# A change to a kernel

A Trainium2 kernel in raw Bass. Each change is traced through the code before it is run; then its result is given, and at the end why.

## The inputs

From the reference program:

~~~python
kernel_name = 'mk_gnn_preln_d1_gnn_r8_fca230'
_drawn_inputs = setup_inputs
def setup_inputs(seed: int=0):
    np.random.seed(seed)
    _w = jnp.asarray
    def _rec_inputs():
        import jax
        import jax.numpy as jnp
        _gk = jax.random.key(seed)
        x = -0.000202 + 1 * jax.random.normal(jax.random.fold_in(_gk, 1), (6250, 64), jnp.float32)
        _s = jax.random.randint(jax.random.fold_in(_gk, 2), (100000,), 0, 6250, jnp.int32)
        _d = jax.random.randint(jax.random.fold_in(_gk, 3), (100000,), 0, 6250, jnp.int32)
        _loop = jnp.arange(6250, dtype=jnp.int32)
        src = jnp.concatenate([_s, _d, _loop])
        dst = jnp.concatenate([_d, _s, _loop])
        _o = jnp.argsort(dst, stable=True)
        src = src[_o]
        dst = dst[_o]
        edge_attr_64 = -5.16925e-05 + 1.00005 * jax.random.normal(jax.random.fold_in(_gk, 11), (206250, 64), jnp.float32)
        return (x, src, dst, edge_attr_64)
    x, src, dst, edge_attr_64 = _rec_inputs()
    def _L0_gnn_setup():
        import jax, jax.numpy as jnp
        import numpy as np
        N_NODES = 12500
        N_EDGES = 200000
        D = 64
        key = jax.random.key(seed)
        ks = jax.random.split(key, 7)
        x = jax.random.normal(ks[0], (N_NODES, D), dtype=jnp.float32)
        edge_index = jax.random.randint(ks[1], (2, N_EDGES), 0, N_NODES, dtype=jnp.int64)
        edge_attr = jax.random.normal(ks[2], (N_EDGES, D), dtype=jnp.float32)
        s = 1.0 / np.sqrt(D)
        W1 = jax.random.normal(ks[3], (D, D), dtype=jnp.float32) * s
        b1 = jnp.zeros((D,), dtype=jnp.float32)
        W2 = jax.random.normal(ks[4], (D, D), dtype=jnp.float32) * s
        b2 = jnp.zeros((D,), dtype=jnp.float32)
        return {'x': x, 'edge_index': edge_index, 'edge_attr': edge_attr, 'W1': W1, 'b1': b1, 'W2': W2, 'b2': b2}
    _L0_gnn_all = _L0_gnn_setup()
    _L0_gnn_in = {k: v for k, v in _L0_gnn_all.items() if k in ('W1', 'b1', 'W2', 'b2')}
    del _L0_gnn_all
    return {'x': x, 'src': src, 'dst': dst, 'edge_attr_64': edge_attr_64, 'L0_gnn_W1': _L0_gnn_in['W1'], 'L0_gnn_b1': _L0_gnn_in['b1'], 'L0_gnn_W2': _L0_gnn_in['W2'], 'L0_gnn_b2': _L0_gnn_in['b2']}
def setup_inputs(seed=0):
    import zlib
    import numpy as np
    out = dict(_drawn_inputs(seed))
    spreads = {'L0_gnn_b1': (0.0, 0.8), 'L0_gnn_b2': (0.0, 0.8)}
    factors = {}
    for name, (base, spread) in spreads.items():
        noise = np.random.default_rng([zlib.crc32(name.encode()), seed]).standard_normal(out[name].shape)
        drawn = base * np.exp(spread * noise) if base else spread * noise
        out[name] = jnp.asarray(drawn.astype(out[name].dtype))
    for name, factor in factors.items():
        out[name] = (out[name] * factor).astype(out[name].dtype)
    return out
~~~

## The kernel

This version passes the check below. Parts that the changes do not touch are left out, as marked.

~~~python
from contextlib import ExitStack
import numpy as np
import concourse.bass as bass
from concourse import mybir
from concourse.alu_op_type import AluOpType as ALU
ACT = mybir.ActivationFunctionType
F32 = mybir.dt.float32
I32 = mybir.dt.int32
U8 = mybir.dt.uint8
AX_X = mybir.AxisListType.X
P = 128
D = 64
EPS = 1e-5
ROW_BYTES = 4 * D
N_NODES = 6250
N_EDGES = 206250
NODES_PER_PART = -(-N_NODES // P)
NODES_PAD = NODES_PER_PART * P
GROUP = 7
N_GROUPS = NODES_PER_PART // GROUP
assert N_GROUPS * GROUP == NODES_PER_PART
TILES_PER_CHUNK = 13
CHUNK = TILES_PER_CHUNK * P
N_CHUNKS = -(-N_EDGES // CHUNK)
EDGES_PAD = N_CHUNKS * CHUNK
SLOTS = 4
PAIR = 2
PAIRS = SLOTS // PAIR
# ... lines 29 to 33 left out
BLOCK = 64
ENDS = 2
SEGMENT_STEPS = 3
# ... lines 37 to 43 stand in the diff
FIRST_PART_TURN = 2
LOOP_PARTS = TURNS - FIRST_PART_TURN
# ... lines 46 to 55 left out
PE_MAX = 4
# ... lines 57 to 60 left out
CAND = GROUP
ROWS_AT = (28, 16)
ROWS_A_LOAD = 16
ROW_TILES = (TURNS - 1) * PAIRS * sum(ROWS_AT) // P
def row_chunk(k):
    half = -(-P * (k + 1) // sum(ROWS_AT)) - 1
    return half // PAIRS + 1, half % PAIRS * PAIR + (k + 1) % PAIR
ROW_CHUNKS = [row_chunk(k) for k in range(ROW_TILES)]
PE_SPARED = ROW_CHUNKS[2::5]
assert (TURNS - 1, SLOTS - 1) not in ROW_CHUNKS and len(set(ROW_CHUNKS)) == ROW_TILES
assert len(PE_SPARED) % PE_MAX == 0
# ... lines 72 to 80 stand in the diff
SCALE = 2048.0
# ... lines 82 to 88 stand in the diff
    return TILES_PER_CHUNK - pe_tiles(t, u) - row_tiles(t, u)
def pe_before(t, u, i=0):
    return sum(pe_tiles(c // SLOTS, c % SLOTS) for c in range(t * SLOTS + u)) + i
def pool_through(t, u):
    return sum(pool_tiles(k, u) for k in range(t + 1))
# ... lines 94 to 97 left out
    before = [turn for turn, slot in ROW_CHUNKS[:k] if slot == u]
    return before[-1] * SLOTS + u if before else None
def cand_bank(t, u, i):
    return pe_before(t, u, i) % CAND_BANKS
def bank_uses_before(t, u, i):
    before = pe_before(t, u, i)
    return before - CAND_BANKS + 1 if before >= CAND_BANKS else None
# ... lines 105 to 111 stand in the diff
    key_table = nc.dram_tensor("key_table", [P, P * PE_MAX], F16, kind="Internal").ap()
    with ExitStack() as ctx:
        def sb(name, shape, dt=F32):
# ... lines 115 to 124 stand in the diff
        part_out = sb("part_out", [2 * D, PART // 2])
# ... lines 126 to 133 stand in the diff
        root_seen = sb("root_seen", [P, 1])
        part_ends_i = sb("part_ends_i", [P, N_CHUNKS], I32)
# ... lines 136 to 140 left out
        eps_col = sb("eps_col", [P, 1])
        iota_i = sb("iota_i", [P, P], I32)
        iota_p = sb("iota_p", [P, 1], I32)
        iota_f = sb("iota_f", [P, P])
        iota_pf = sb("iota_pf", [P, 1])
        ident = sb("ident", [P, P])
# ... lines 147 to 160 left out
        idx_all = sb("idx_all", [P, N_CHUNKS, TILES_PER_CHUNK], I32)
# ... lines 162 to 170 left out
        msg = parts[:, 0, :, :].rearrange("p d r -> p (d r)").rearrange("p (r d) -> p r d", d=D)
        rows_of = parts.rearrange("p k d r -> p k (d r)").rearrange("p k (r d) -> p k r d", d=D)
        ends = [sb(f"ends{u}", [P, ENDS, D]) for u in range(SLOTS)]
        onehot = [sb(f"onehot{u}", [P, ENDS, WIN]) for u in range(SLOTS)]
        src_k = sb("src_k", [P, P * PE_MAX], I32)
# ... lines 176 to 182 stand in the diff
        key_bias = sb("key_bias", [P, KEY_BLOCKS])
        hot_bias = sb("hot_bias", [P, 1])
        table_hi = sb("table_hi", [P, KEY_BLOCKS, D, CAND], F16)
        table_lo = sb("table_lo", [P, KEY_BLOCKS, D, CAND], F16)
        key_pair = [sb(f"key_pair{h}", [P, PAIR, P * PE_MAX], F16) for h in range(PAIRS)]
        key = [key_pair[u // PAIR][:, u % PAIR, :] for u in range(SLOTS)]
        keyhot = [sb(f"keyhot{i}", [P, KEY_BLOCKS, P * PE_MAX], F16) for i in range(2)]
        quot_k = [keyhot[0][:, 2 * i:2 * i + 2, :].rearrange("p a e -> p (a e)").bitcast(F32) for i in range(2)]
# ... lines 191 to 205 left out
        stray_hot = keyhot[0][:, 0:4, :].rearrange("p a e -> p (a e)")[:, 0:2 * TILES_PER_CHUNK * BLOCK].bitcast(F32) \
            .rearrange("p (r w) -> p r w", w=BLOCK)
        ps_edge = ctx.enter_context(nc.psum_tensor("ps_edge", [P, 2 * BANK], F32))
        ps = [ctx.enter_context(nc.psum_tensor(f"ps{i}", [P, BANK], F32)) for i in range(2)] + \
# ... lines 210 to 219 stand in the diff
        part_ends_made = sem("part_ends_made")
        weights_loaded = sem("weights_loaded")
        consts_made = sem("consts_made")
# ... lines 223 to 229 stand in the diff
        summed_sq = sem("summed_sq")
        std_ready = sem("std_ready")
        h_ready = sem("h_ready")
        h_stored = sem("h_stored")
        turned = sem("turned")
        turned_copied = sem("turned_copied")
        outside_ready = sem("outside_ready")
        outside_counted = sem("outside_counted")
# ... lines 238 to 244 stand in the diff
        table_hi_made = sem("table_hi_made")
        table_made = sem("table_made")
        key_loaded = [sem(f"key_loaded{h}") for h in range(PAIRS)]
# ... lines 248 to 251 left out
        first_idx_loaded = sem("first_idx_loaded")
# ... lines 253 to 257 left out
        gathered = [sem(f"gathered{u}") for u in range(SLOTS)]
# ... lines 259 to 264 left out
        key_bias_made = sem("key_bias_made")
        key_distances = sem("key_distances")
# ... lines 267 to 273 stand in the diff
        g_gathered = sem("g_gathered")
        g_summed = sem("g_summed")
# ... lines 276 to 293 left out
        def slot_rows(t, u):
            shift = 1 - row_tiles(t, u)
            return gath_wide[u][:, shift:shift + TILES_PER_CHUNK, :]
        def gather_rows(rows, idx, tiles, signal, released=None):
            for r in range(tiles):
                if released is not None and r in released:
                    nc.gpsimd.wait_ge(cands_ready, released[r])
                nc.gpsimd.indirect_dma_start(
                    out=rows[:, r, :], out_offset=None, in_=h_table,
                    in_offset=bass.IndirectOffsetOnAxis(ap=idx[:, r:r + 1], axis=0),
                ).then_inc(signal, 16)
        def first(t):
            return isinstance(t, int) and t == 0
# ... lines 307 to 317 left out
        def scatter_ends(u, bank, signal):
            for k in range(ENDS):
                last = nc.tensor.matmul(bank[k * D:(k + 1) * D, :], ends[u][:, k, :], onehot[u][:, k, :],
                                        start=True, stop=True)
            last.then_inc(signal, 1)
        def scatter_strays(bank, signal):
            for r in range(TILES_PER_CHUNK):
                half = slice(r % 2 * D, r % 2 * D + D)
                last = nc.tensor.matmul(bank[half, 0:BLOCK], msg[:, r, :], stray_hot[:, r, :], start=(r < 2),
                                        stop=(r >= TILES_PER_CHUNK - 2))
# ... lines 328 to 337 stand in the diff
            layer_of(agg[:, MARGIN + nodes:MARGIN + nodes + n], n, out, done)
        def layer_of(nodes, n, out, done):
            for half in range(2):
                last = nc.tensor.matmul(out[half * D:(half + 1) * D, :], w1_sb[:, :],
                                        nodes[:, half * (n // 2):(half + 1) * (n // 2)], start=True, stop=True)
            last.then_inc(done, 1)
        def first_relu(out, bank, ready):
            nc.scalar.activation(out, bank, ACT.Relu, bias=b1_sb[:, 0:1]).then_inc(ready, 1)
        def second_layer(z1, out, done):
            for half in range(2):
                rows = slice(half * D, (half + 1) * D)
                last = nc.tensor.matmul(out[rows, :], w2_sb[rows, :], z1[rows, :], start=True, stop=True)
            last.then_inc(done, 1)
        def add_residual(out, x, bank, ready):
            nc.vector.scalar_tensor_tensor(out=out, in0=bank, scalar=b2_sb[:, 0:1], in1=x, op0=ALU.add,
                                           op1=ALU.add).then_inc(ready, 1)
# ... lines 354 to 357 left out
        def end_bank(part, layer):
            start, stop = END_PARTS[part - LOOP_PARTS]
            return ps_cand[2 * (part - LOOP_PARTS) + layer][:, 0:(stop - start) // 2]
        def first_end_layer(part, done):
            first_layer(END_PARTS[part - LOOP_PARTS][0], END_PARTS[part - LOOP_PARTS][1] - END_PARTS[part - LOOP_PARTS][0],
                        end_bank(part, 0), done)
# ... lines 364 to 373 stand in the diff
            for g in range(N_GROUPS):
                sp.wait_ge(h_ready, g + 1)
                sp.dma_start(h_store[:, g, :], h_a[:, group_rows(g), :].rearrange("p b d -> p (b d)")
                             ).then_inc(h_stored, 16)
            sp.wait_ge(keys_made, 1)
            sp.dma_start(key_table, key_h[:, :]).then_inc(keys_stored, 16)
            sp.wait_ge(keys_stored, 16)
            for h in range(1, PAIRS):
                sp.dma_start(key_pair[h][:, :, :].rearrange("p c e -> p (c e)"),
                             key_table[h * PAIR:(h + 1) * PAIR].rearrange("c e -> (c e)").partition_broadcast(P)
                             ).then_inc(key_loaded[h], 16)
# ... lines 385 to 448 left out
            with sp.If(flag > 0):
                with sp.Fori(0, N_CHUNKS) as c:
# ... lines 451 to 453 left out
                    sp.dma_start(edge_pair[0][:, 0:1, :, :], edges_t[:, bass.ds(c, 1), :, :]).then_inc(g_edge_loaded, 16)
                sp.wait_ge(out_stored, 16 * N_PARTS)
                with sp.Fori(0, LOOP_PARTS) as k:
                    sp.dma_start(part_x[:, :], x_t[:, bass.ds(k * (PART // 2), PART // 2)]).then_inc(again_loaded, 16)
                    sp.wait_ge(again_out, k + 1)
                    sp.sem_inc(store_begun, 1)
                    sp.dma_start(out[:, bass.ds(k * (PART // 2), PART // 2)], part_out[:, :]).then_inc(again_stored, 16)
                    sp.wait_ge(again_stored, k * 16 + 16)
                    sp.sem_inc(store_begun, 1)
# ... lines 463 to 467 left out
        def _(pool):
            nc.gpsimd.iota(iota_i[:, :], [[1, P]], base=0, channel_multiplier=0).then_inc(iota_made, 1)
            nc.gpsimd.iota(iota_p[:, :], [[0, 1]], base=0, channel_multiplier=1).then_inc(iota_made, 1)
            nc.gpsimd.iota(key_iota_i[:, :], [[P, KEY_BLOCKS]], base=0, channel_multiplier=1).then_inc(iota_made, 1)
            part_ends = part_ends_i[:, :].rearrange("p (t u) -> p t u", u=SLOTS)
            nc.gpsimd.iota(part_ends[:, :, 0:1], [[PART, TURNS], [0, 1]], base=-PART, channel_multiplier=0
# ... lines 474 to 497 stand in the diff
                pool.wait_ge(summed, t * SLOTS + (u + 1))
                n, m, k = pool_tiles(t, u), pe_tiles(t, u), row_tiles(t, u)
                released = {i * n // m: pe_before(t, u, i) + 1 for i in range(m)}
                if not alone(t, u):
                    gather_rows(slot_rows(t, u)[:, k:, :], idx_all[:, t * SLOTS + u, k:], n, gathered[u], released)
                    return
                early = n - END_LATE
                gather_rows(slot_rows(t, u)[:, m:, :], idx_all[:, t * SLOTS + u, m:], early, gathered[u],
                            {r: count for r, count in released.items() if r < early})
                gather_rows(slot_rows(t, u)[:, END_EARLY:, :], idx_all[:, t * SLOTS + u, END_EARLY:], END_LATE, gathered_late,
# ... lines 508 to 517 stand in the diff
                with pool.Fori(0, N_CHUNKS) as c:
                    pool.wait_ge(g_free, c + 1)
                    pool.wait_ge(g_idx_loaded, c * 16 + 16)
                    pool.sem_inc(slot_taken, 1)
                    gather_rows(gath[0], idx_again, TILES_PER_CHUNK, g_gathered)
# ... lines 523 to 560 stand in the diff
                                     ACT.Copy, scale=SCALE).then_inc(table_hi_made, 1)
                if g == KEYS_BEHIND:
                    spread_keys()
            def zero_odd_half():
                act.wait_ge(ident_made, 1)
                nc.scalar.activation(agg[D:2 * D, :], iota_f[D:2 * D, 0:1].to_broadcast([D, AGG_COLS]), ACT.Copy,
                                     scale=0.0).then_inc(odd_half_zeroed, 1)
            agg_rows = agg[0:D, MARGIN:MARGIN + NODES_PAD].rearrange("d (a p b) -> d a b p", a=N_GROUPS, b=GROUP)
            def copy_turned(g):
                for k, n in enumerate(TURN_ROWS):
                    b = sum(TURN_ROWS[:k])
                    act.wait_ge(turned, g * len(TURN_ROWS) + k + 1)
                    nc.scalar.activation(agg_rows[:, g, b:b + n, :],
                                         ps[turn_bank(g, k)][0:D, 0:n * P].rearrange("d (b p) -> d b p", p=P),
                                         ACT.Copy).then_inc(turned_copied, 1)
            def copy_edges(t, u):
                if u % PAIR == 0 or first(t):
                    act.wait_ge(edge_loaded[u // PAIR], t * 16 + 16)
                nc.scalar.activation(edge_near, edge[u], ACT.Copy).then_inc(edge_copied, 1)
            def key_differences(t, u):
                n = pe_tiles(t, u) * P
                if u % PAIR == 0 or first(t):
                    act.wait_ge(key_loaded[u // PAIR], t * 16 + 16)
                if u >= 2 or not first(t):
                    act.wait_ge(cands_ready, pe_before(*back(t, u, 1)) + CANDS_FREE)
                for a in range(KEY_BLOCKS):
                    last = nc.scalar.activation(keyhot[u % 2][:, a, 0:n], key[u][:, P * PE_MAX - n:], ACT.Abs,
                                                bias=key_bias[:, a:a + 1])
# ... lines 589 to 595 stand in the diff
                key_differences(t, u)
                key_hots(t, u)
# ... lines 598 to 615 stand in the diff
            act.wait_ge(weights_loaded, 16 * WEIGHT_LOADS)
# ... lines 617 to 643 left out
        def _(dve):
            steps = [0]
            def then(ins):
                steps[0] += 1
                ins.then_inc(dve_step, 1)
                dve.wait_ge(dve_step, steps[0])
            nc.vector.memset(ones_col[:, :], 1.0)
            nc.vector.memset(hot_bias[:, :], 1.0 / SCALE)
            nc.vector.memset(eps_col[:, :], EPS).then_inc(consts_made, 1)
            dve.wait_ge(iota_made, 3)
            nc.vector.tensor_copy(key_iota[:, :], key_iota_i[:, :])
            nc.vector.tensor_scalar(key_bias[:, :], key_iota_i[:, :], -1.0, None, ALU.mult).then_inc(key_bias_made, 1)
            nc.vector.tensor_copy(iota_pf[:, :], iota_p[:, :])
# ... lines 657 to 666 stand in the diff
                return nc.vector.tensor_scalar(out, steps_of[1], -ROUND, None, ALU.add)
# ... lines 668 to 680 stand in the diff
                                        ALU.add).then_inc(summed_sq, 1)
            def inverse(half, groups):
                j = slice(groups[0] * GROUP, (groups[-1] + 1) * GROUP)
                dve.wait_ge(std_ready, half + 1)
# ... lines 685 to 695 stand in the diff
                square_sums(g)
            for g in range(N_GROUPS - FIRST_HALF - 1, FIRST_HALF):
                scaled(g)
            inverse(1, range(FIRST_HALF, N_GROUPS))
# ... lines 700 to 737 left out
            def outside_edges():
# ... lines 739 to 750 left out
                then(nc.vector.scalar_tensor_tensor(out=outside_1[:, :], in0=least_room[:, :],
                                                    scalar=0.0, in1=outside_0[:, :],
                                                    op0=ALU.is_lt, op1=ALU.max))
                nc.vector.scalar_tensor_tensor(out=outside[:, :], in0=last_base[:, :],
# ... lines 755 to 761 stand in the diff
            def mask_candidates(t, u, i):
                c = t * SLOTS + u
                mask = cand_mask[:, bass.ds(c * PE_MAX + (PE_MAX - pe_tiles(t, u) + i), 1), :]
                dve.wait_ge(cands_ready, pe_before(t, u, i) + (1 + CANDS_FREE))
                nc.vector.tensor_tensor(picked[i][:, :, :],
                                        ps_cand[cand_bank(t, u, i)][:, 0:D * CAND].rearrange("p (d b) -> p d b", b=CAND),
                                        mask.to_broadcast([P, D, CAND]), ALU.mult).then_inc(masked, 1)
            def add_candidates(t, u, i):
                column = i if alone(t, u) else TILES_PER_CHUNK - pe_tiles(t, u) + i
                dve.wait_ge(masked, pe_before(t, u, i) + 1)
                nc.vector.tensor_reduce(slot_rows(t, u)[:, column, :], picked[i][:, :, :], AX_X, ALU.add).then_inc(selected, 1)
# ... lines 773 to 805 left out
            def part_edges(t, u):
                dve.wait_ge(summed, t * SLOTS + (u + 1 + SLOTS))
                for k in range(ENDS):
                    last = nc.vector.scalar_tensor_tensor(
# ... lines 810 to 836 left out
            def end_products(c, cols, summed_through):
# ... lines 838 to 842 left out
                for k in range(ENDS):
                    last = nc.vector.scalar_tensor_tensor(
# ... lines 845 to 847 left out
                last.then_inc(parted, 1)
            def window_base(t, u):
                return dve.value_load(base_i[0:1, bass.ds(t * SLOTS + u, 1)], min_val=0, max_val=N_NODES - 1)
            def accumulate(t, u, base=None, scattered_through=0, behind=False):
# ... lines 852 to 857 left out
                nc.vector.tensor_tensor(agg[:, window], agg[:, window],
                                        scatter_window(t, u), ALU.add).then_inc(accumulated, 1)
            def chunk(t, u, since=2, between=None, late=(6, 5)):
                if u == 0:
                    candidate_masks(t)
                if u % 2:
                    for n in late:
# ... lines 865 to 887 stand in the diff
                    window_places(FAR_CHUNKS)
# ... lines 889 to 928 left out
            with dve.If(flag > 0):
# ... lines 930 to 947 left out
                with dve.Fori(0, N_CHUNKS) as c:
# ... lines 949 to 956 left out
                    with dve.Fori(0, N_BLOCKS) as b:
                        done = c * N_BLOCKS + b
                        dve.wait_ge(g_step, done + c + 8)
                        nc.vector.tensor_tensor(stray_hot, iota_grid(BLOCK),
                                                stray_rel[:, :].unsqueeze(2).to_broadcast([P, TILES_PER_CHUNK, BLOCK]),
                                                ALU.is_equal).then_inc(g_onehot, 1)
                        dve.wait_ge(g_onehot, done + 1)
                        nc.vector.tensor_scalar(stray_rel[:, :], stray_rel[:, :], -float(BLOCK), None,
                                                ALU.add).then_inc(g_step, 1)
                        dve.wait_ge(g_scattered, done + 1)
                        block = bass.ds(b * BLOCK + MARGIN, BLOCK)
                        nc.vector.tensor_tensor(agg[:, block], agg[:, block], ps[0][:, 0:BLOCK], ALU.add).then_inc(g_accumulated, 1)
                        dve.wait_ge(g_accumulated, done + 1)
                with dve.Fori(0, LOOP_PARTS) as k:
                    nc.vector.tensor_copy(again_nodes, agg[:, bass.ds(k * PART + MARGIN, PART)]).then_inc(again_copied, 1)
# ... lines 972 to 976 left out
                dve.wait_ge(again_layer2, LAST + 1)
# ... lines 978 to 986 stand in the diff
                    for i in range(n):
                        last = nc.tensor.transpose(ps[turn_bank(g, k)][0:D, i * P:(i + 1) * P],
                                                   h_a[:, g * GROUP + sum(TURN_ROWS[:k]) + i, :], ident[:, :])
                    last.then_inc(turned, 1)
            def first_candidates():
# ... lines 992 to 1001 stand in the diff
                        if a == KEY_BLOCKS - 1:
                            last.then_inc(cands_ready, 1)
            def candidates(t, u):
                c = t * SLOTS + u
                pe.wait_ge(act_hots, c + 1)
                for i in range(pe_tiles(t, u)):
                    bank = ps_cand[cand_bank(t, u, i)]
# ... lines 1009 to 1011 left out
                    for a in range(KEY_BLOCKS):
                        for half in (table_hi, table_lo):
                            last = nc.tensor.matmul(bank[:, 0:D * CAND], keyhot[u % 2][:, a, i * P:(i + 1) * P],
# ... lines 1015 to 1017 left out
                    last.then_inc(cands_ready, 1)
            def scatter_rows(c, cols, done):
                u = c % SLOTS
                bank = scatter_window(c // SLOTS, u)
                pe.wait_ge(parted, done)
                for r in range(cols.start, cols.stop):
                    for k in range(ENDS):
                        last = nc.tensor.matmul(bank[k * D:(k + 1) * D, :], rows_of[:, k, r, :], onehot[u][:, k, :],
                                                start=(r == 0), stop=(r == TILES_PER_CHUNK - 1))
                if cols.stop == TILES_PER_CHUNK:
                    last.then_inc(scattered, 1)
            def scatter_chunk(t, u):
                c = t * SLOTS + u
                if u % PAIR:
# ... lines 1032 to 1058 stand in the diff
                scatter_chunk(*back(t, u, 2))
                if (t, u) == (TURNS - 1, PAIR):
                    candidates(t, u + 1)
                if layer and u < PAIR:
# ... lines 1063 to 1071 left out
            pe.wait_ge(masked, pe_before(TURNS - 1, SLOTS - 1, 1))
            first_end_layer(PENULT, layer1_done)
            pe.wait_ge(z1_ready, PENULT + 1)
            pe.wait_ge(masked, pe_before(TURNS - 1, SLOTS - 1, 2))
# ... lines 1076 to 1090 left out
            with pe.If(flag > 0):
# ... lines 1092 to 1098 left out
                with pe.Fori(0, LOOP_PARTS) as k:
# ... lines 1100 to 1105 left out
                    pe.sem_inc(second_begun, 1)
# ... lines 1107 to 1110 left out
def kernel(x, src, dst, edge_attr_64, L0_gnn_W1, L0_gnn_b1, L0_gnn_W2, L0_gnn_b2):
# ... lines 1112 to 1114 left out
    x_pad = np.zeros((NODES_PAD, D), x.dtype)
# ... lines 1116 to 1119 left out
    src_pe = np.concatenate([src_pe[:-1, :, -PE_MAX:], src_pe[-1:, :, :PE_MAX]]).transpose(0, 2, 1)
    src_keys = np.zeros((P, PE_MAX * P), np.int32)
    src_keys[:N_CHUNKS] = src_pe.reshape(N_CHUNKS, PE_MAX * P)
    src_rows = np.stack([src.reshape(N_CHUNKS, P, TILES_PER_CHUNK)[t * SLOTS + u, :, 0] for t, u in ROW_CHUNKS])
# ... lines 1124 to 1131 stand in the diff
        "src_keys": src_keys,
        "src_cands": src_pe.transpose(2, 0, 1),
        "dst_t": dst.reshape(N_CHUNKS, P, TILES_PER_CHUNK).transpose(1, 0, 2),
        "base_t": dst[::CHUNK],
# ... lines 1136 to 1151 left out
~~~

## The check

Each version is built for the chip and then run in the instruction-level simulator with its race detector on. The run must end, and the outputs must be finite and agree with the reference within bounds. A version can fail by a data race, a semaphore race, a deadlock, NaN or inf, wrong values, a read of memory that it has not written, or a refusal by the build. The simulator fills memory that was never written with NaN and refuses most reads of bytes that still belong to an earlier tile.

## Change 1, to the kernel above

~~~diff
--- before.py
+++ after.py
@@ -37,7 +37,7 @@
 N_BLOCKS = NODES_PAD // BLOCK
 BANK = 512
 TURN_ROWS = (4, GROUP - 4)
-TURNS_BESIDE = ((0, 1, 2, 3), (4, 5), (6,), ())
+TURNS_BESIDE = ((0, 1), (2, 3), (4, 5), (6,))
 FIRST_HALF = 4
 NEAR_CHUNKS, FAR_CHUNKS = slice(0, 3 * SLOTS), slice(3 * SLOTS, N_CHUNKS)
 PART = 192
@@ -72,9 +72,8 @@
 KEY_BLOCKS = N_GROUPS
 KEYS_BEHIND = 1
 POOL_LOW = 3
-WARM_ROWS = (P, P - 1, P // 2)
-FIRST_NEAR = 1
-NEAR_GROUPS = sum(len(g) for g in TURNS_BESIDE[:FIRST_NEAR + 1])
+NEAR_GROUPS = sum(len(g) for g in TURNS_BESIDE[:3])
+X_COLS = -(-NODES_PER_PART // 2)
 CAND_BANKS = 4
 F16 = mybir.dt.float16
 BF16 = mybir.dt.bfloat16
@@ -82,7 +81,7 @@
 assert D ** 0.5 * SCALE < 65504
 ROUND = 1.5 * 2.0 ** 23
 def pe_tiles(t, u):
-    return PE_MAX - int((t, u) in PE_SPARED)
+    return PE_MAX - int((t, u) in PE_SPARED) if (t, u) != (0, 0) else 0
 def row_tiles(t, u):
     return int((t, u) in ROW_CHUNKS)
 def pool_tiles(t, u):
@@ -105,7 +104,9 @@
 def row_share(t, h, edges):
     begin = ((t - 1) * PAIRS + h) * sum(ROWS_AT) + (ROWS_AT[0] if edges else 0)
     return range(begin, min(begin + ROWS_AT[edges], P * ROW_TILES))
-def build(nc, x_rows, x_t, src_t, src_rows, src_keys, src_cands, dst_t, base_t, edges_t, w1, b1, w2, b2, out):
+def x_piece(g):
+    return slice(((g * GROUP - 1) // 2 + 1) * P, ((g + 1) * GROUP - 1) // 2 * P + P)
+def build(nc, x_nodes, x_cols, x_t, src_t, src_rows, src_keys, src_cands, dst_t, base_t, edges_t, w1, b1, w2, b2, out):
     h_table = nc.dram_tensor("h_table", [NODES_PAD, D], F32, kind="Internal").ap()
     h_bytes = h_table.rearrange("n d -> (n d)").bitcast(U8)
     h_store = h_table.rearrange("(a p b) d -> p a (b d)", a=N_GROUPS, p=P)
@@ -115,10 +116,10 @@
             return ctx.enter_context(nc.sbuf_tensor(name, shape, dt))
         def sem(name):
             return ctx.enter_context(nc.semaphore(name))
-        xh = sb("xh", [P, 2 * NODES_PER_PART, D])
-        x_a = xh[:, 0:NODES_PER_PART, :]
-        h_a = xh[:, NODES_PER_PART:, :]
-        edge_sum = x_a.rearrange("p j d -> p (j d)")[:, 0:TILES_PER_CHUNK * D].rearrange("p (r d) -> p r d", d=D)
+        x_c = sb("x_c", [2 * D, X_COLS * P])
+        h_a = sb("h_a", [P, NODES_PER_PART, D])
+        centring = sb("centring", [2 * D, D])
+        edge_sum = x_c[:, 0:TILES_PER_CHUNK * D].rearrange("p (r d) -> p r d", d=D)
         x_sq = sb("x_sq", [P, NODES_PER_PART, D])
         part_x = sb("part_x", [2 * D, PART // 2])
         part_z1 = sb("part_z1", [2 * D, PART // 2])
@@ -126,8 +127,11 @@
         end_x = sb("end_x", [2 * D, END_COLS // 2])
         end_z1 = sb("end_z1", [2 * D, END_COLS // 2])
         end_out = sb("end_out", [2 * D, END_COLS // 2])
-        row_sum = sb("row_sum", [P, NODES_PER_PART])
-        row_mean = sb("row_mean", [P, NODES_PER_PART])
+        near_sum = sb("near_sum", [P, TILES_PER_CHUNK])
+        near_mean = sb("near_mean", [P, TILES_PER_CHUNK])
+        near_ssq = sb("near_ssq", [P, TILES_PER_CHUNK])
+        near_std = sb("near_std", [P, TILES_PER_CHUNK])
+        near_rstd = sb("near_rstd", [P, TILES_PER_CHUNK])
         row_ssq = sb("row_ssq", [P, NODES_PER_PART])
         row_std = sb("row_std", [P, NODES_PER_PART])
         row_rstd = sb("row_rstd", [P, NODES_PER_PART])
@@ -176,7 +180,6 @@
         key_h = sb("key_h", [P, P * PE_MAX], F16)
         row_pick = sb("row_pick", [P, PAIR, P], F16)
         src_c = sb("src_c", [P, N_CHUNKS, PE_MAX], I32)
-        warm = sb("warm", [P, len(WARM_ROWS), D])
         cand_mask = sb("cand_mask", [P, N_CHUNKS * PE_MAX, CAND])
         key_iota_i = sb("key_iota_i", [P, KEY_BLOCKS], I32)
         key_iota = sb("key_iota", [P, KEY_BLOCKS])
@@ -210,10 +213,16 @@
             [ps_edge[:, i * BANK:(i + 1) * BANK] for i in range(2)]
         edge_near = ps_edge[:, 0:TILES_PER_CHUNK * D].rearrange("p (r d) -> p r d", d=D)
         ps_cand = [ctx.enter_context(nc.psum_tensor(f"ps_cand{i}", [P, BANK], F32)) for i in range(CAND_BANKS)]
+        group_bank = [bank[:, 0:GROUP * D].rearrange("p (b d) -> p b d", d=D) for bank in ps_cand[:CAND_BANKS - 1] + ps]
+        keys_bank = ps_cand[CAND_BANKS - 1]
         x_loaded = [sem(f"x_loaded{g}") for g in range(N_GROUPS)]
         meta_loaded = sem("meta_loaded")
         keys_loaded = sem("keys_loaded")
-        dve_sums = sem("dve_sums")
+        near_centred = sem("near_centred")
+        near_squared = sem("near_squared")
+        near_summed = sem("near_summed")
+        near_std_ready = sem("near_std_ready")
+        centring_made = sem("centring_made")
         part_loaded = sem("part_loaded")
         second_begun = sem("second_begun")
         store_begun = sem("store_begun")
@@ -223,7 +232,6 @@
         iota_made = sem("iota_made")
         odd_half_zeroed = sem("odd_half_zeroed")
         ident_made = sem("ident_made")
-        mean_ready = sem("mean_ready")
         dve_step = sem("dve_step")
         centred = sem("centred")
         squared = sem("squared")
@@ -238,7 +246,6 @@
         flag_ready = sem("flag_ready")
         keys_made = sem("keys_made")
         keys_stored = sem("keys_stored")
-        key_step = sem("key_step")
         row_picked = sem("row_picked")
         masks_made = sem("masks_made")
         keys_spread = sem("keys_spread")
@@ -267,7 +274,6 @@
         act_hots = sem("act_hots")
         scattered = sem("scattered")
         accumulated = sem("accumulated")
-        warmed = sem("warmed")
         g_free = sem("g_free")
         g_idx_loaded = sem("g_idx_loaded")
         g_edge_loaded = sem("g_edge_loaded")
@@ -328,10 +334,6 @@
             last.then_inc(signal, 1)
         def turn_bank(g, k):
             return g % 2 * len(TURN_ROWS) + k
-        def centre(engine, g):
-            return engine.tensor_tensor(x_a[:, group_rows(g), :], x_a[:, group_rows(g), :],
-                                        row_mean[:, group_rows(g)].unsqueeze(2).to_broadcast([P, GROUP, D]),
-                                        ALU.subtract)
         def group_rows(g):
             return slice(g * GROUP, (g + 1) * GROUP)
         def first_layer(nodes, n, out, done):
@@ -364,10 +366,11 @@
         block = ctx.enter_context(nc.Block())
         @block.sync
         def _(sp):
-            for g in range(1, N_GROUPS, 2):
-                sp.dma_start(x_a[:, group_rows(g), :], x_rows[:, g, :, :]).then_inc(x_loaded[g], 16)
+            sp.dma_start(x_c[:, x_piece(1)], x_cols[:, x_piece(1)]).then_inc(x_loaded[1], 16)
+            sp.dma_start(idx_all[:, 0:SLOTS, :], src_t[:, 0:SLOTS, :]).then_inc(first_idx_loaded, 16)
+            for g in range(3, N_GROUPS, 2):
+                sp.dma_start(x_c[:, x_piece(g)], x_cols[:, x_piece(g)]).then_inc(x_loaded[g], 16)
             sp.dma_start(src_k[:, :], src_keys).then_inc(keys_loaded, 16)
-            sp.dma_start(idx_all[:, 0:SLOTS, :], src_t[:, 0:SLOTS, :]).then_inc(first_idx_loaded, 16)
             for h in range(PAIRS):
                 sp.dma_start(edge_pair[h][:, :, :, :], edges_t[:, h * PAIR:(h + 1) * PAIR, :, :]
                              ).then_inc(edge_loaded[h], 16)
@@ -474,24 +477,12 @@
                            ).then_inc(part_ends_made, 1)
             nc.gpsimd.iota(part_ends[:, :, 1:SLOTS], [[PART, TURNS], [0, SLOTS - 1]], base=0, channel_multiplier=0
                            ).then_inc(part_ends_made, 1)
-            for g in range(N_GROUPS):
-                pool.wait_ge(mean_ready, g + 1)
-                centre(nc.gpsimd, g).then_inc(centred, 1)
-            pool.wait_ge(keys_loaded, 16)
-            nc.gpsimd.tensor_scalar(quot_k[0], src_k[:, :], 1.0 / CAND, -(CAND // 2) / CAND, ALU.mult,
-                                    ALU.add).then_inc(key_step, 1)
-            pool.wait_ge(key_step, 1)
-            nc.gpsimd.tensor_scalar(quot_k[1], quot_k[0], ROUND, None, ALU.add).then_inc(key_step, 1)
-            pool.wait_ge(key_step, 2)
-            nc.gpsimd.tensor_scalar(key_h[:, :], quot_k[1], -ROUND, None, ALU.add).then_inc(keys_made, 1)
-            pool.wait_ge(iota_made, 3)
-            for i, n in enumerate(WARM_ROWS):
-                nc.gpsimd.indirect_dma_start(
-                    out=warm[0:n, i, :], out_offset=None, in_=x_rows.rearrange("p a b d -> (p a b) d"),
-                    in_offset=bass.IndirectOffsetOnAxis(ap=iota_p[0:n, 0:1], axis=0),
-                ).then_inc(warmed, 16)
-            pool.wait_ge(first_idx_loaded, 16)
-            pool.wait_ge(h_stored, 16 * N_GROUPS)
+            def gather_first():
+                for r in range(TILES_PER_CHUNK):
+                    nc.gpsimd.indirect_dma_start(
+                        out=slot_rows(0, 0)[:, r, :], out_offset=None, in_=x_nodes,
+                        in_offset=bass.IndirectOffsetOnAxis(ap=idx_all[:, 0, r:r + 1], axis=0),
+                    ).then_inc(gathered[0], 16)
             def gather_chunk(t, u):
                 if (t, u) == (1, 0):
                     pool.wait_ge(late_idx_loaded, 16)
@@ -508,10 +499,13 @@
                             {r - early: count for r, count in released.items() if r >= early})
             pool.sem_inc(summed, SLOTS)
             pool.sem_inc(cands_ready, CANDS_FREE)
+            pool.wait_ge(first_idx_loaded, 16)
+            gather_first()
+            pool.wait_ge(h_stored, 16 * N_GROUPS)
             for t in range(TURNS):
                 for u in range(SLOTS):
-                    gather_chunk(t, u)
-            pool.wait_ge(warmed, 16 * len(WARM_ROWS))
+                    if (t, u) != (0, 0):
+                        gather_chunk(t, u)
             pool.wait_ge(flag_ready, 1)
             flag = pool.value_load(outside_i[0:1, 0:1], min_val=0, max_val=P)
             with pool.If(flag > 0):
@@ -523,38 +517,30 @@
         @block.scalar
         def _(act):
             for g in range(0, N_GROUPS, 2):
-                act.dma_start(x_a[:, group_rows(g), :], x_rows[:, g, :, :]).then_inc(x_loaded[g], 16)
+                act.dma_start(x_c[:, x_piece(g)], x_cols[:, x_piece(g)]).then_inc(x_loaded[g], 16)
             act.dma_start(dst_i[:, :, :], dst_t).then_inc(meta_loaded, 16)
             act.dma_start(base_i[:, :], base_t.partition_broadcast(P)).then_inc(meta_loaded, 16)
             act.dma_start(src_c[:, :, :], src_cands).then_inc(meta_loaded, 16)
             act.wait_ge(consts_made, 1)
             nc.scalar.activation(root_seen[:, :], eps_col[:, :], ACT.Sqrt)
-            def mean(g):
-                act.wait_ge(dve_sums, g + 1)
-                nc.scalar.activation(row_mean[:, group_rows(g)], row_sum[:, group_rows(g)], ACT.Copy,
-                                     scale=1.0 / D).then_inc(mean_ready, 1)
             def square(g):
                 act.wait_ge(centred, g + 1)
-                nc.scalar.activation(x_sq[:, group_rows(g), :], x_a[:, group_rows(g), :], ACT.Square
+                nc.scalar.activation(x_sq[:, group_rows(g), :], group_bank[g], ACT.Square
                                      ).then_inc(squared, 1)
             def deviation(groups):
                 j = slice(groups[0] * GROUP, (groups[-1] + 1) * GROUP)
                 act.wait_ge(summed_sq, groups[-1] + 1)
                 nc.scalar.activation(row_std[:, j], row_ssq[:, j], ACT.Sqrt, bias=eps_col[:, 0:1],
                                      scale=1.0 / D).then_inc(std_ready, 1)
-            for g in range(N_GROUPS):
-                mean(g)
-                if g >= 2:
-                    square(g - 2)
+            for g in range(FIRST_HALF + 1):
+                square(g)
             deviation(range(FIRST_HALF))
-            for g in range(N_GROUPS - 2, N_GROUPS):
+            for g in range(FIRST_HALF + 1, N_GROUPS):
                 square(g)
             deviation(range(FIRST_HALF, N_GROUPS))
             def spread_keys():
-                for u in range(PAIR):
-                    act.wait_ge(keys_spread, u + 1)
-                    nc.scalar.activation(key[u], ps_cand[CAND_BANKS - 1 - u][:, 0:P * PE_MAX], ACT.Copy
-                                         ).then_inc(key_loaded[0], 16 // PAIR)
+                act.wait_ge(keys_spread, 1)
+                nc.scalar.activation(key[1], keys_bank[:, 0:P * PE_MAX], ACT.Copy).then_inc(key_loaded[0], 16)
             for g in range(N_GROUPS):
                 act.wait_ge(h_ready, g + 1)
                 nc.scalar.activation(table_hi[:, g, :, :], h_a[:, group_rows(g), :].rearrange("p b d -> p d b"),
@@ -589,7 +575,7 @@
                 last.then_inc(key_distances, 1)
             def key_hots(t, u):
                 n = pe_tiles(t, u) * P
-                act.wait_ge(key_distances, t * SLOTS + u)
+                act.wait_ge(key_distances, t * SLOTS + u - 1)
                 nc.scalar.activation(keyhot[u % 2][:, :, 0:n], keyhot[u % 2][:, :, 0:n], ACT.Relu,
                                      bias=hot_bias[:, 0:1], scale=-1.0 / SCALE).then_inc(act_hots, 1)
             def compare_keys(t, u):
@@ -598,18 +584,32 @@
             def copy_next(t, u):
                 act.wait_ge(parted, t * SLOTS + u)
                 copy_edges(t, u)
-            act.sem_inc(act_hots, 1)
+            def near_square():
+                act.wait_ge(near_centred, 1)
+                nc.scalar.activation(msg, slot_rows(0, 0), ACT.Square).then_inc(near_squared, 1)
+            def near_deviation():
+                act.wait_ge(near_summed, 1)
+                nc.scalar.activation(near_std[:, :], near_ssq[:, :], ACT.Sqrt, bias=eps_col[:, 0:1], scale=1.0 / D
+                                     ).then_inc(near_std_ready, 1)
+            act.sem_inc(act_hots, 2)
             act.wait_ge(key_bias_made, 1)
-            for u in range(SLOTS - 1):
-                compare_keys(0, u + 1)
-                for g in TURNS_BESIDE[u]:
-                    copy_turned(g)
-                if u == FIRST_NEAR:
-                    act.wait_ge(turned_copied, NEAR_GROUPS * len(TURN_ROWS))
-                    copy_edges(0, 1)
+            for g in TURNS_BESIDE[0]:
+                copy_turned(g)
+            compare_keys(0, 2)
+            near_square()
+            near_deviation()
+            for g in TURNS_BESIDE[1]:
+                copy_turned(g)
+            compare_keys(0, 3)
+            for g in TURNS_BESIDE[2]:
+                copy_turned(g)
+            act.wait_ge(turned_copied, NEAR_GROUPS * len(TURN_ROWS))
+            copy_edges(0, 1)
+            compare_keys(1, 0)
+            for g in TURNS_BESIDE[3]:
+                copy_turned(g)
             copy_next(0, 2)
             zero_odd_half()
-            compare_keys(1, 0)
             for u in range(1, SLOTS):
                 copy_next(*back(1, u, 2))
                 compare_keys(1, u)
@@ -657,10 +657,11 @@
             then(nc.vector.tensor_copy(iota_f[:, :], iota_i[:, :]))
             nc.vector.tensor_scalar(ident[:, :], iota_f[:, :], iota_pf[:, 0:1], None,
                                     ALU.is_equal).then_inc(ident_made, 1)
-            for u in range(PAIR):
-                last = nc.vector.tensor_scalar(row_pick[:, u, :], iota_pf[:, 0:1].to_broadcast([P, P]), float(u), None,
-                                               ALU.is_equal)
-            last.then_inc(row_picked, 1)
+            dve.wait_ge(ident_made, 1)
+            nc.vector.scalar_tensor_tensor(out=centring[:, :], in0=ident[:, 0:D], scalar=-1.0 / D, in1=ident[:, D:2 * D],
+                                           op0=ALU.add, op1=ALU.add).then_inc(centring_made, 1)
+            nc.vector.tensor_scalar(row_pick[:, 1, :], iota_pf[:, 0:1].to_broadcast([P, P]), 1.0, None, ALU.is_equal
+                                    ).then_inc(row_picked, 1)
             def quotient(out, steps_of, n):
                 then(nc.vector.tensor_scalar(steps_of[0], n, 1.0 / CAND, -(CAND // 2) / CAND, ALU.mult, ALU.add))
                 then(nc.vector.tensor_scalar(steps_of[1], steps_of[0], ROUND, None, ALU.add))
@@ -668,13 +669,9 @@
             def compare_first_keys():
                 dve.wait_ge(key_loaded[0], 16)
                 for a in range(KEY_BLOCKS):
-                    last = nc.vector.tensor_scalar(keyhot[0][:, a, :], key[0], key_iota[:, a:a + 1], 1.0 / SCALE,
+                    last = nc.vector.tensor_scalar(keyhot[1][:, a, :], key[1], key_iota[:, a:a + 1], 1.0 / SCALE,
                                                    ALU.is_equal, ALU.mult)
                 last.then_inc(keyhot_ready, 1)
-            for g in range(N_GROUPS):
-                dve.wait_ge(x_loaded[g], 16)
-                nc.vector.tensor_reduce(row_sum[:, group_rows(g)], x_a[:, group_rows(g), :], AX_X,
-                                        ALU.add).then_inc(dve_sums, 1)
             def square_sums(g):
                 dve.wait_ge(squared, g + 1)
                 nc.vector.tensor_reduce(row_ssq[:, group_rows(g)], x_sq[:, group_rows(g), :], AX_X,
@@ -685,11 +682,13 @@
                 then(nc.vector.reciprocal(row_rstd[:, j], row_std[:, j]))
             def scaled(g):
                 nc.vector.scalar_tensor_tensor(
-                    out=h_a[:, group_rows(g), :], in0=x_a[:, group_rows(g), :], scalar=0.0,
+                    out=h_a[:, group_rows(g), :], in0=group_bank[g], scalar=0.0,
                     in1=row_rstd[:, group_rows(g)].unsqueeze(2).to_broadcast([P, GROUP, D]),
                     op0=ALU.max, op1=ALU.mult).then_inc(h_ready, 1)
             for g in range(FIRST_HALF + 1):
                 square_sums(g)
+            dve.wait_ge(keys_loaded, 16)
+            quotient(key_h[:, :], quot_k, src_k[:, :]).then_inc(keys_made, 1)
             inverse(0, range(FIRST_HALF))
             for g in range(FIRST_HALF + 1, N_GROUPS):
                 scaled(g - FIRST_HALF - 1)
@@ -755,7 +754,7 @@
                                                scalar=float(LAST_NODES + MARGIN), in1=outside_1[:, :],
                                                op0=ALU.is_lt, op1=ALU.max).then_inc(outside_ready, 1)
             def begin_picks(t, u):
-                if u > 0 or not first(t):
+                if pe_before(t, u):
                     dve.wait_ge(selected, pe_before(t, u))
                 if u == 0:
                     dve.wait_ge(masks_made, t + 1)
@@ -865,23 +864,44 @@
                         accumulate(*back(t, u, n), scattered_through=n - late[-1], behind=True)
                 if since >= 1:
                     combine(*back(t, u, 1), between, back(t, u, 2) if since >= 2 else None)
+            def near_centre():
+                dve.wait_ge(gathered[0], 16 * TILES_PER_CHUNK)
+                then(nc.vector.tensor_reduce(near_sum[:, :], slot_rows(0, 0), AX_X, ALU.add))
+                then(nc.vector.tensor_scalar(near_mean[:, :], near_sum[:, :], 1.0 / D, None, ALU.mult))
+                nc.vector.tensor_tensor(slot_rows(0, 0), slot_rows(0, 0),
+                                        near_mean[:, :].unsqueeze(2).to_broadcast([P, TILES_PER_CHUNK, D]),
+                                        ALU.subtract).then_inc(near_centred, 1)
+            def near_square_sums():
+                dve.wait_ge(near_squared, 1)
+                nc.vector.tensor_reduce(near_ssq[:, :], msg, AX_X, ALU.add).then_inc(near_summed, 1)
+            def near_scaled():
+                dve.wait_ge(near_std_ready, 1)
+                then(nc.vector.reciprocal(near_rstd[:, :], near_std[:, :]))
+                then(nc.vector.scalar_tensor_tensor(
+                    out=slot_rows(0, 0), in0=slot_rows(0, 0), scalar=0.0,
+                    in1=near_rstd[:, :].unsqueeze(2).to_broadcast([P, TILES_PER_CHUNK, D]), op0=ALU.max, op1=ALU.mult))
+            near_centre()
             dve.wait_ge(row_idx_loaded, 16)
             nc.vector.tensor_scalar(row_at[:, :], row_idx[:, :], float(ROW_BYTES), None, ALU.mult).then_inc(row_at_made, 1)
             dve.wait_ge(meta_loaded, 16 * 3)
             candidate_numbers()
             candidate_masks(0)
+            near_square_sums()
             for k in range(ENDS):
                 sides(NEAR_CHUNKS, k)
             window_places(NEAR_CHUNKS)
+            near_scaled()
             combine(0, 0)
             chunk(0, 2, late=())
             chunk(0, 3, late=())
+            chunk(1, 0)
             dve.wait_ge(odd_half_zeroed, 1)
             nc.vector.memset(agg[0:D, 0:MARGIN], 0.0)
             dve.wait_ge(turned_copied, N_GROUPS * len(TURN_ROWS))
             nc.vector.memset(agg[0:D, MARGIN + NODES_PAD:], 0.0).then_inc(accumulated, 1)
             for u in range(SLOTS):
-                chunk(1, u, late=(5,) if u == 1 else (6, 5))
+                if u > 0:
+                    chunk(1, u, late=(5,) if u == 1 else (6, 5))
                 if u < ENDS:
                     sides(FAR_CHUNKS, u)
                 if u == ENDS:
@@ -978,9 +998,15 @@
                 add_residual(end_out[:, end_cols(LAST)], end_x[:, end_cols(LAST)], end_bank(LAST, 1), again_out)
         @block.tensor
         def _(pe):
+            def centre_group(g):
+                pe.wait_ge(x_loaded[g], 16)
+                for b in range(GROUP):
+                    col, half = (g * GROUP + b) // 2, (g * GROUP + b) % 2 * D
+                    last = nc.tensor.matmul(group_bank[g][:, b, :], x_c[half:half + D, col * P:(col + 1) * P],
+                                            centring[half:half + D, :], start=True, stop=True)
+                last.then_inc(centred, 1)
             def turn_h(g):
-                pe.wait_ge(ident_made, 1)
-                pe.wait_ge(h_ready, g + 1)
+                pe.wait_ge(h_ready, N_GROUPS)
                 for k, n in enumerate(TURN_ROWS):
                     if g >= 2:
                         pe.wait_ge(turned_copied, (g - 2) * len(TURN_ROWS) + k + 1)
@@ -992,10 +1018,10 @@
                 pe.wait_ge(keyhot_ready, 1)
                 for a in range(KEY_BLOCKS):
                     pe.wait_ge(table_made, a + 1)
-                    for i in range(pe_tiles(0, 0)):
+                    for i in range(pe_tiles(0, 1)):
                         for half in (table_hi, table_lo):
-                            last = nc.tensor.matmul(ps_cand[cand_bank(0, 0, i)][:, 0:D * CAND],
-                                                    keyhot[0][:, a, i * P:(i + 1) * P],
+                            last = nc.tensor.matmul(ps_cand[cand_bank(0, 1, i)][:, 0:D * CAND],
+                                                    keyhot[1][:, a, i * P:(i + 1) * P],
                                                     half[:, a, :, :].rearrange("p d b -> p (d b)"),
                                                     start=(a == 0 and half is table_hi),
                                                     stop=(a == KEY_BLOCKS - 1 and half is table_lo))
@@ -1032,27 +1058,32 @@
                     pe.wait_ge(accumulated, c + 1)
                 pe.wait_ge(ends_ready, c + 1)
                 scatter_ends(u, scatter_window(t, u), scattered)
-            for g in TURNS_BESIDE[0][:2]:
-                turn_h(g)
+            pe.wait_ge(centring_made, 1)
+            for g in range(N_GROUPS):
+                centre_group(g)
             pe.wait_ge(row_picked, 1)
             pe.wait_ge(keys_made, 1)
-            for u in range(PAIR):
-                nc.tensor.matmul(ps_cand[CAND_BANKS - 1 - u][:, 0:P * PE_MAX], row_pick[:, u, :], key_h[:, :],
-                                 start=True, stop=True).then_inc(keys_spread, 1)
+            nc.tensor.matmul(keys_bank[:, 0:P * PE_MAX], row_pick[:, 1, :], key_h[:, :], start=True, stop=True
+                             ).then_inc(keys_spread, 1)
+            for g in TURNS_BESIDE[0]:
+                turn_h(g)
             first_candidates()
-            for g in TURNS_BESIDE[0][2:]:
+            for g in TURNS_BESIDE[1]:
                 turn_h(g)
-            for u in range(1, SLOTS):
+            for u in range(2, SLOTS):
                 candidates(0, u)
                 for g in TURNS_BESIDE[u]:
                     turn_h(g)
-            pe.wait_ge(turned_copied, N_GROUPS * len(TURN_ROWS))
-            scatter_chunk(0, 0)
+            def first_scatter():
+                pe.wait_ge(turned_copied, N_GROUPS * len(TURN_ROWS))
+                scatter_chunk(0, 0)
             def pair(t, u, layer):
                 candidates(t, u)
                 if layer and u >= PAIR:
                     pe.wait_ge(z1_ready, t - (FIRST_PART_TURN - 1))
                     second_layer(part_z1[:, :], part_bank[1], layer2_done)
+                if (t, u) == (1, 0):
+                    first_scatter()
                 if (t, u) != (TURNS - 1, PAIR):
                     candidates(t, u + 1)
                 scatter_chunk(*back(t, u, 3))
@@ -1124,8 +1155,13 @@
     dst = np.concatenate([np.asarray(dst), np.asarray(dst)[N_EDGES - 1:].repeat(extra)])
     edges = np.full((EDGES_PAD, D), -1e30, np.float32)
     edges[:N_EDGES] = np.asarray(edge_attr_64)
+    x_cols = np.zeros((2, D, X_COLS, P), x.dtype)
+    by_column = x_pad.reshape(N_GROUPS, P, GROUP, D).transpose(3, 0, 2, 1).reshape(D, NODES_PER_PART, P)
+    x_cols[0], x_cols[1, :, :NODES_PER_PART // 2] = by_column[:, 0::2], by_column[:, 1::2]
+    x_cols = x_cols.reshape(2 * D, X_COLS * P)
     arrays = {
-        "x_rows": x_pad.reshape(N_GROUPS, P, GROUP, D).transpose(1, 0, 2, 3),
+        "x_nodes": x_pad,
+        "x_cols": x_cols,
         "x_t": np.concatenate([x_pad.T[:, s:e].reshape(D, 2, -1).transpose(1, 0, 2).reshape(2 * D, -1) for s, e in PARTS], 1),
         "src_t": src.reshape(N_CHUNKS, P, TILES_PER_CHUNK).transpose(1, 0, 2),
         "src_rows": src_rows,
~~~

### Trace

1. The diff, in order.
 - Constants: `TURNS_BESIDE` is regrouped, `NEAR_GROUPS` = 2+2+2 = 6 and `X_COLS` = 25. `pe_tiles(0,0)` becomes 0.
 - Buffers: `xh` is split into `x_c` and `h_a`. `centring` and five `near_*` tiles are added; `warm`, `row_sum` and `row_mean` go.
 - PSUM: `group_bank` covers ps_cand[0..2] and ps[0..3]; `keys_bank` is ps_cand[3].
 - SP and ACT load `x_c` pieces. Pool loses centring, key arithmetic and warm gathers, and gathers chunk 0 from `x_nodes`.
 - ACT squares from PSUM, spreads only key[1], and starts `act_hots` at 2.
 - DVE makes `centring`, does the key quotient, normalises chunk 0 and runs `chunk(1, 0)` earlier.
 - PE centres by matmul, and its first scatter moves into `pair(1,0)`. The host adds `x_nodes` and `x_cols`.

2. Are the `x_c` pieces complete? Piece 0 spans columns 0..3, piece 1 spans 4..6, piece 2 spans 7..10. Group 1 starts at j=7, which is column 3, odd half, so it comes from piece 0. PE already passed `x_loaded[0]`, so the read is covered. Group 6 ends at j=48, column 24, even half, and 25 columns exist. The host's odd side has 24 filled and one zero column that is never used.

3. Is the centring matrix right? `ident[:, 0:D] - 1/D + ident[:, D:2*D]` gives delta minus 1/64 on partitions 0..63 and the same on 64..127. The matmul gives x minus its mean, [128, 64]. Seven outputs take 448 of 512 columns. Each is a single start=True product, so clearing written-bits harms no earlier finished output. `dve.wait_ge(ident_made, 1)` precedes the read, and `centring_made` is awaited by PE.

4. Can adjacent matmuls in `centre_group` collide? Even b uses rows 0..63 and odd b uses rows 64..127, both into one bank and all quadrants. The Trainium skill's PSUM page says TensorE writes from different row tiles into one bank and quadrant can raise a collision on silicon. Nothing but queue order separates them. The check is a simulator whose race detector may or may not model this within one engine; byte ranges are disjoint and PE completes matmuls in program order. It stays an open risk.

5. Bank reuse. ACT `square(g)` waits `centred`, and DVE `scaled(g)` waits the deviation that follows the squares. `turn_h` now waits `h_ready >= 7`, so ps[0..3] and ps_cand[0..2] have been read by both engines. `first_candidates` follows the first turns on PE. Its use of ps_cand[3] follows `keyhot_ready`, which follows ACT's copy through `key_loaded[0]`. Ordered.

6. Vector operands: `scaled` has one PSUM input and one SBUF input. Legal.

7. Key path. DVE's `quotient` uses `quot_k` inside keyhot[0]. ACT's first write of keyhot[0] is `compare_keys(0,2)`, after `keys_spread`, itself after `keys_made`. `compare_first_keys` writes keyhot[1]. ACT reuses it for chunk 3 after cands_ready 4 + CANDS_FREE, when chunk 1 is multiplied. Chunk (1,0) waits 8 + CANDS_FREE, when chunk 2 is done.

8. Counts. Chunk 2 is the first increment of `key_distances`, and `key_hots` waits 2 - 1 = 1. `act_hots` is 2 + 1 = 3 and `candidates(0,2)` waits 3. Chunk (1,0) reaches 5 and PE waits 5. `cand_bank(0,1,i)` = i. `begin_picks(0,1)` skips its wait because pe_before is 0. With m = 0 a division n//m would never be evaluated, and Pool skips (0,0) anyway.

9. Does SP reload key_pair[0] too early, given `act_hots` starts at 2? The SP loop's waits are left out; no fault can be rested on them.

10. Chunk 0 rows. Table row n is node n in `h_store`, and `x_pad` has the same order, so indices match. `gathered[0]` gets 13*16, and pool_tiles(0,0) is now 13. DVE waits for all 208. Sum, mean and subtract are chained by `then`; ACT squares into `msg` after `near_centred`. DVE sums after `near_squared`, and rescales after `near_std_ready`, chained again. max(x,0)*rstd equals the table's formula.

11. `edge_sum` now aliases x_c columns 0..831. DVE writes it long after `squared`, which follows `centred`, so PE's reads are over.

12. `edge_near` occupies ps_edge, turn banks 2 and 3, used by odd groups 1, 3, 5. The wait for 6*2 = 12 copies covers group 5. Group 6 uses banks 0 and 1.

13. Is there a cycle? PE turns 4 and 5 after `candidates(0,2)`, whose banks need `masked` 1..4 from chunk 1. ACT copies edge (0,1) only after those turns. So DVE must mask chunk 1 before needing `edge_copied` for it. Likewise turn 6 needs chunk 2 masked before edge (0,2). The body of `combine` is left out. The order is plausible, since selected rows must exist before edges are added, but no printed line closes it.

14. The moved `chunk(1, 0)` has u even, so the printed `accumulate` branch is not entered and agg is untouched before the memsets. Its combine(0,3) needs ACT's copy (0,2). ACT reaches that before `zero_odd_half`, which waits only `ident_made`. PE's `candidates(1,0)` needs masked from chunk 3, produced by that call. `first_scatter` then precedes `candidates(1,1)`. DVE's chunk(1,1) accumulates (0,0) before combining (1,0), so its scatter is already issued.

15. Space: +256 for x_c, +256 for centring, +260 for near tiles, -392 and -768 for removals, a net fall. Semaphores grow by one.

16. The printed waits order every new access. The riskiest is reuse of the seven centred banks, closed by `pe.wait_ge(h_ready, N_GROUPS)`. Remaining doubts are the row-tile writes of step 4 (a race, if modelled) and the hidden order in `combine` (a deadlock). A pass is the likelier forecast.

Verdict before the run: it passes the check (chance of passing: 66 in 100).

### Result

The version failed with a data race.

~~~text
PsumBankConflict: PSUM bank conflict (core 0): PE WRITE(ps_cand0) and the earlier PE WRITE(ps_cand0) both use PSUM bank 4, partitions 0-31, and nothing orders them: the earlier instruction is PE instruction #1 and engine PE is only synchronized with PE instructions through #0. PSUM collision: two Tensor Engine matmuls from different row tiles (stationary operands at SBUF partitions 0 and 64, tiling mode 64x128) write the same PSUM bank quadrant (partitions 0-127 and 0-127) without ordering. The PE array runs different row tiles of one tiling mode concurrently; on trn2 this is NRT error 1004 (PSUM_COLLISION) at 4 or more fp32 columns per matmul and silently wrong sums at 1-2 columns.
Prior Instruction I-20045 :  PE Matmult wait:S[x_loaded0]>=16 out=[dt.float32@ps_cand0_set:[[512, 128], [1, 64]]] in=[dt.float32@centring_set:[[64, 64], [1, 64]], dt.float32@x_c_set:[[3200, 64], [1, 128]]] start_tensor_calc=True stop_tensor_calc=True tile_size=(64, 128) tile_position=(0, 0) 
Current Instruction I-20046 :  PE Matmult out=[dt.float32@ps_cand0_set+64:[[512, 128], [1, 64]]] in=[dt.float32@centring_set+4096:[[64, 64], [1, 64]], dt.float32@x_c_set+204800:[[3200, 64], [1, 128]]] start_tensor_calc=True stop_tensor_calc=True tile_size=(64, 128) tile_position=(64, 0) 
~~~

## Trying a fix

Step 4 already found this fault. In `centre_group`, the products for `b` = 0 and 1 are I-20045 at tile (0, 0) and I-20046 at tile (64, 0). Both write `ps_cand0`, bank 4, over all 128 partitions, in a 64x128 mode. A repair needs one row tile per bank: full-height products against a zero-padded matrix.

~~~diff
--- before.py
+++ after.py
@@ -119,5 +119,5 @@
         x_c = sb("x_c", [2 * D, X_COLS * P])
         h_a = sb("h_a", [P, NODES_PER_PART, D])
-        centring = sb("centring", [2 * D, D])
+        centring = sb("centring", [2 * D, 2 * D])
         edge_sum = x_c[:, 0:TILES_PER_CHUNK * D].rearrange("p (r d) -> p r d", d=D)
         x_sq = sb("x_sq", [P, NODES_PER_PART, D])
@@ -659,6 +659,9 @@
                                     ALU.is_equal).then_inc(ident_made, 1)
             dve.wait_ge(ident_made, 1)
-            nc.vector.scalar_tensor_tensor(out=centring[:, :], in0=ident[:, 0:D], scalar=-1.0 / D, in1=ident[:, D:2 * D],
-                                           op0=ALU.add, op1=ALU.add).then_inc(centring_made, 1)
+            nc.vector.memset(centring[0:D, D:2 * D], 0.0)
+            nc.vector.memset(centring[D:2 * D, 0:D], 0.0)
+            nc.vector.tensor_scalar(centring[0:D, 0:D], ident[0:D, 0:D], -1.0 / D, None, ALU.add)
+            nc.vector.tensor_scalar(centring[D:2 * D, D:2 * D], ident[D:2 * D, D:2 * D], -1.0 / D, None, ALU.add
+                                    ).then_inc(centring_made, 1)
             nc.vector.tensor_scalar(row_pick[:, 1, :], iota_pf[:, 0:1].to_broadcast([P, P]), 1.0, None, ALU.is_equal
                                     ).then_inc(row_picked, 1)
@@ -1003,6 +1006,6 @@
                 for b in range(GROUP):
                     col, half = (g * GROUP + b) // 2, (g * GROUP + b) % 2 * D
-                    last = nc.tensor.matmul(group_bank[g][:, b, :], x_c[half:half + D, col * P:(col + 1) * P],
-                                            centring[half:half + D, :], start=True, stop=True)
+                    last = nc.tensor.matmul(group_bank[g][:, b, :], x_c[:, col * P:(col + 1) * P],
+                                            centring[:, half:half + D], start=True, stop=True)
                 last.then_inc(centred, 1)
             def turn_h(g):
~~~

All centring products now use one 128-row tile, so queue order suffices. Zero blocks cancel the neighbouring node, and every column arrives whole in one piece, so nothing unwritten is read. `centring` grows by 256 bytes per partition, still within the net fall of step 15. The four block writes are disjoint, and the last one signals. What may still fail is hidden: the order inside `combine`, or a reload of `key_pair[0]` released by `act_hots` starting at 2. Chance of passing: 69 in 100.

The patched version passed the check.

The pass confirms that one row tile per bank removes the conflict, and that neither hidden risk in the forecast stopped the run; the patched version was not run on a chip. The patch cures the fault and adds no wait. The try's "A repair needs one row tile per bank" is too strict: a wait for the one row tile's matmul to complete before the other row tile writes the bank would also order them. It gives up the half-height contraction and 256 bytes per partition. The products in which `half` is 0 or `D` now differ in the columns of `centring`, not in its rows. The printed code shows no second place to mend.

## Why change 1 failed

The deciding rule is in the Trainium skill's PSUM page: two TensorE writes from different row tiles of one tiling mode into one bank and quadrant collide, with error 1004 at 4 or more fp32 columns per matmul. These products have 64 columns each, so they would harm a chip.

Before the change, the centring was an elementwise subtraction by `centre` on Pool, in SBUF, so no row tiles took part in it. The printed `second_layer` also alternates row halves, but it writes `out[rows, :]`, so its halves land in different quadrants.

The trace in hindsight. Step 4 reached the exact hazard. It was then left open with "may or may not model this within one engine; byte ranges are disjoint and PE completes matmuls in program order". Disjoint bytes do not matter, because the rule goes by bank and quadrant. In-order completion does not keep two row tiles from writing at the same time.

The skill page's case matched with nothing unknown about the code, and the check fails a version for a data race. Step 4's "Even b uses rows 0..63 and odd b uses rows 64..127" holds only for even g; for odd g the halves swap, and the hazard is the same.

Step 3's argument that single `start=True` products are harmless covers written-bits only, not collisions. Step 16 says "The printed waits order every new access", which contradicts step 4 and goes beyond step 9, where the waits on the reload of `key_pair[0]` are left out. It then names bank reuse as the riskiest access instead of these writes. The deadlock doubted in step 13 did not occur in the patched version, which keeps that schedule.

To carry over. When a change issues matmuls from different row tiles of one tiling mode, such as operands at SBUF partitions 0 and 64, check whether any two with no wait between them write the same PSUM bank and quadrant. Neither disjoint columns nor queue order on TensorE separates different row tiles.
